# A change to a kernel

A Trainium2 kernel in raw Bass. Each change is traced through the code before it is run; then its result is given, and at the end why.

## The inputs

From the reference program:

~~~python
kernel_name = 'mk_gnn_resnorm_d4_gnn_r16_839b92'
~~~

The reference program's inputs, by name, type and shape:

~~~text
x: float32 [6250, 256]
src: int32 [106250]
dst: int32 [106250]
edge_weight: float32 [106250]
L0_gnn_w_self: float32 [256, 256]
L0_gnn_w_neigh: float32 [256, 256]
L1_gnn_W1: float32 [3, 256, 256]
L1_gnn_b1: float32 [3, 256]
L1_gnn_W2: float32 [3, 256, 256]
L1_gnn_b2: float32 [3, 256]
L1_gnn_eps: float32 [3]
L1_gnn_gamma: float32 [3, 256]
L1_gnn_beta: float32 [3, 256]
L2_gnn_W_gc: float32 [256, 256]
L2_gnn_b_gc: float32 [256]
L2_gnn_W_res: float32 [256, 256]
L2_gnn_b_res: float32 [256]
L2_gnn_Wg: float32 [256, 64]
L2_gnn_bg: float32 [64]
L2_gnn_w1: float32 [64, 256, 512]
L2_gnn_b1: float32 [64, 512]
L2_gnn_w2: float32 [64, 512, 256]
L2_gnn_b2: float32 [64, 256]
L2_gnn_gamma: float32 [256]
L2_gnn_beta: float32 [256]
L3_gnn_weight: float32 [256, 256]
L3_gnn_learnable_diag: float32 [256]
L3_gnn_bias: float32 [256]
~~~

## The kernel

This version passes the check below. Parts that the changes do not touch are left out, as marked.

~~~python
import itertools
import concourse.bass as bass
from concourse import mybir
from contextlib import ExitStack
N = 6250
E = 106250
D = 256
P = 128
NT = -(-N // P)
LAST = N - (NT - 1) * P
NPAD = NT * P
QT = 4
NQ = -(-NT // QT)
QW = QT * D
# ... lines 15 to 24 left out
PASSES = 6
# ... lines 26 to 29 left out
HID = 512
CAP = 1024
MB = 4
MC = -(-((2 * N + (P - 1) * NE) // P) // MB) * MB
# ... lines 34 to 37 left out
def general(nc, ctx, a, out, PS):
    f32, i32, u32, bf16 = mybir.dt.float32, mybir.dt.int32, mybir.dt.uint32, mybir.dt.bfloat16
    ALU, ACT, AX = mybir.AluOpType, mybir.ActivationFunctionType, mybir.AxisListType
    DS = bass.DynSlice
# ... lines 42 to 44 left out
    def sem(name):
        s = ctx.enter_context(nc.semaphore(f"general_{name}"))
        numbers.append(s.num)
        return s
# ... lines 49 to 55 left out
    X = sb("X", NT * D)
    Hb = sb("Hb", NT * D)
    ACC = sb("ACC", NT * D)
    ring = sb("ring", 4 * QW)
    pick = sb("pick", 2 * QW)
    REC = sb("REC", NCH * 4)
    TTS = [sb(f"TT{b}", NCH, i32) for b in range(2)]
    WA = sb("WA", 2 * 2 * D)
    VEC = sb("VEC", 4 * D)
# ... lines 65 to 91 left out
    ET = TTS[0][:, 0:MC]
    def bank(b, w=512, off=0):
        return PS[:, b * 512 + off:b * 512 + off + w]
    Z = ring[:, 0:2 * QW]
# ... lines 96 to 100 left out
    s_lot = [sem(f"record_lot{j}_loaded") for j in range(2)]
# ... lines 102 to 114 left out
    s_dve = sem("vector_steps")
# ... lines 116 to 159 left out
    s_wl = [sem(f"expert_weights{j}_loaded") for j in range(MB)]
    s_xl = [sem(f"expert_rows{j}_loaded") for j in range(MB)]
# ... lines 162 to 166 left out
    s_yc = sem("expert_outputs_copied")
# ... lines 168 to 193 left out
    GW = NT * NE
    LOG, OH1, OH2, MM = (Hb[:, n * GW:(n + 1) * GW] for n in range(4))
    W1B = [Hb[:, j * 2048:j * 2048 + 1024] for j in range(MB)]
    W2B = [Hb[:, j * 2048 + 1024:j * 2048 + 2048] for j in range(MB)]
    HT = [Hb[:, 8192 + j * 512:8704 + j * 512] for j in range(MB)]
    B1T0 = 10240
    B1T = Hb[:, B1T0:B1T0 + 256]
    B2B = [Hb[:, 10496 + j * 256:10752 + j * 256] for j in range(MB)]
    XSB, XTB, YB = ([ring[:, (m * MB + j) * 256:(m * MB + j + 1) * 256] for j in range(MB)] for m in range(3))
# ... lines 203 to 208 left out
    def wait(e, s, value):
        e.wait_ge(s, value)
        if not isinstance(value, int):
            e.sem_inc(s_idle, 1)
    class Steps:
        def __init__(self, e, s):
            self.e, self.s, self.at, self.n, self.alone = e, s, 0, 0, False
        def link(self, ins):
            ins.then_inc(self.s, 1)
            self.at = self.at + 1
            self.n += 1
            wait(self.e, self.s, self.at) if self.alone else self.e.wait_ge(self.s, self.at)
            self.alone = False
# ... lines 222 to 235 left out
        last = NT - (NQ - 1) * QT
# ... lines 237 to 256 left out
    def load_values(e, row, c, w, most):
        return nc.values_load_multi_w_load_instructions(
            row[0:1, c:c + w] if fixed(c) else row[0:1, DS(c, w)], engines=(e.engine,), min_val=0, max_val=most,
            skip_runtime_bounds_check_because="the row's numbers are clamped where it is made")[1]
# ... lines 261 to 278 left out
    w1_rows = a["L2_gnn_w1"].rearrange("e d h -> (e d) h")
    w2_rows = a["L2_gnn_w2"].rearrange("e h d -> (e h) d")
    SQ = VEC[:, 0:D]
# ... lines 282 to 301 left out
    def expert_products(pe):
        mm = nc.tensor.matmul
# ... lines 304 to 325 left out
        def hidden(g, j, c):
            pe.wait_ge(s_xt, c + 1)
            pe.wait_ge(s_wl[j], g * 48 + 48)
# ... lines 329 to 335 left out
        def output(j, c):
            pe.wait_ge(s_g, c + 1)
            if not (fixed(c) and c == 0):
                pe.wait_ge(s_yc, c)
            for m in range(4):
                mm(bank(1, D), HT[j][:, m * P:(m + 1) * P], W2B[j][:, m * D:(m + 1) * D], start=m == 0, stop=False)
            mm(bank(1, D), ones[0:1, :], B2B[j][0:1, :], start=False, stop=True).then_inc(s_y, 1)
# ... lines 343 to 361 left out
    def expert_scalar(act, S, normalise):
        fn = nc.scalar.activation
# ... lines 364 to 370 left out
        fn(B1T, bank(2, 4 * NE), ACT.Copy).then_inc(s_b1c, 1)
        act.wait_ge(s_b1c, 1)
        for g, j, c in chunks(act):
            if j == 0:
                experts = load_values(act, ET, c, MB, NE - 1)
            wait(act, s_h, c + 1)
            if not (fixed(c) and c < MB):
                wait(act, s_y, c - (MB - 1))
# ... lines 379 to 382 left out
        for q, nt, _ in groups(act):
            wait(act, s_cen, q + 1)
            if not (fixed(q) and q == 0):
                wait(act, s_bnm, q + 1)
            fn(Z[:, 0:nt * D], part(ACC, q, nt), ACT.Square).then_inc(s_csq, 1)
# ... lines 388 to 391 left out
    def expert_vector(dve, V, statistics):
# ... lines 393 to 422 left out
        v.tensor_scalar(nchb[0:NE, :], ones[0:NE, :], col[0:NE, 1:2], float(P), ALU.mult, ALU.mult).then_inc(s_route, 1)
# ... lines 424 to 455 left out
        for g, j, c in chunks(dve):
# ... lines 457 to 461 left out
            v.tensor_copy(YB[j], bank(1, D)).then_inc(s_yc, 1)
# ... lines 463 to 477 left out
        v.tensor_scalar(VEC[:, 2 * D:3 * D], bank(1, D), 1.0 / N, LN_EPS, ALU.mult, ALU.add).then_inc(s_bns, 1)
# ... lines 479 to 490 left out
    def general_sp(sp):
# ... lines 492 to 527 left out
        sp.dma_start(X[0:LAST, (NT - 1) * D:NT * D], a["x"][(NT - 1) * P:N, :]).then_inc(s_x, 16)
# ... lines 529 to 536 left out
        def store_rows(k):
            for q, nt, _ in groups(sp):
                src = Z[:, QW:QW + nt * D] if k == 3 else part(Hb if k in (1, 2) else X, q, nt)
                sp.wait_ge(s_fin, q + NQ * k + 1)
                if k == PASSES - 1 and fixed(q) and q == NQ - 1:
                    sp.dma_start(out[(NT - 1) * P:N, :], src[0:LAST, :]).then_inc(s_out, 16)
# ... lines 543 to 546 left out
        for k in range(4):
            store_rows(k)
            weights(k + 1)
            if k == 0:
                sp.wait_ge(s_pos[1], 1)
                sp.dma_start(pend, Hb[:, 8 * EW:12 * EW]).then_inc(s_pend, 16)
            if k == 1:
                xz = xs_dram[0:MC * P, :].rearrange("(p r) d -> p r d", p=P)
                for r in range(0, MC, NT):
                    w = min(NT, MC - r)
                    sp.dma_start(xz[:, r:r + w, :], VEC[:, 3 * D:4 * D].unsqueeze(1).broadcast_to((P, w, D))).then_inc(s_zero, 16)
# ... lines 558 to 560 left out
        def store_outputs(j, c):
            rows = ys_dram[c * P:(c + 1) * P, :] if fixed(c) else ys_dram[DS(c * P, P), :]
            sp.dma_start(rows, YB[j]).then_inc(s_ys[j], 16)
        for g, j, c in chunks(sp):
# ... lines 565 to 569 left out
            sp.dma_start(XSB[j], xs_dram[c * P:(c + 1) * P, :] if fixed(c) else xs_dram[DS(c * P, P), :]).then_inc(s_xl[j], 16)
            if not (fixed(g) and g == 0):
                sp.wait_ge(s_yc, c - (MB - 1))
                store_outputs(j, c - MB)
            sp.dma_start(W1B[j].rearrange("p (k n) -> p k n", k=2),
                         w1_rows[DS(e * D, D), :].rearrange("(k p) n -> p k n", p=P)).then_inc(s_wl[j], 16)
            sp.dma_start(W2B[j].rearrange("p (k n) -> p k n", k=4),
                         w2_rows[DS(e * HID, HID), :].rearrange("(k p) n -> p k n", p=P)).then_inc(s_wl[j], 16)
            sp.dma_start(B2B[j][0:1, :], a["L2_gnn_b2"][DS(e, 1), :]).then_inc(s_wl[j], 16)
        for j in range(MB):
            sp.wait_ge(s_yc, MC - MB + j + 1)
# ... lines 581 to 593 left out
    def general_pool(pool):
# ... lines 595 to 613 left out
        def scatter_half(i, h):
            wait(pool, s_staged, i * 2 + h + 1)
# ... lines 616 to 623 left out
        def lot_round(k, i):
            r = i * 2 + sum(LOTS[:k])
            for b in range(2):
                if not (fixed(r) and r == 0):
                    wait(pool, s_win[b], (i + sum(LOTS[:k]) // 2) * (16 * ROUND))
                src = pend[:, (r + b) * W:(r + b + 1) * W] if fixed(r) else pend[:, DS((r + b) * W, W)]
                pool.dma_start(LOT[:, b * W:(b + 1) * W], src).then_inc(s_lot[b], 16)
            for b in range(2):
                wait(pool, s_lot[b], (i + sum(LOTS[:k]) // 2) * 16 + 16)
# ... lines 633 to 641 left out
        def gather_half(k, i, h, first):
            n = i * 2 + NH * k + h
            wait(pool, s_stage, n + 1)
            if not (first and k == 0):
                wait(pool, s_prod, n - 1)
# ... lines 647 to 650 left out
        def prepare(k, q, nt):
            if not (fixed(q) and q == 0):
                wait(pool, s_t, q + NQ * k)
# ... lines 654 to 670 left out
        for k in range(PASSES):
            if k == 5:
                expert_moves(pool, lot_rounds)
            if k:
                wait(pool, s_tab, 16 * NQ * k)
# ... lines 676 to 694 left out
        mm = nc.tensor.matmul
# ... lines 696 to 817 left out
    def general_act(act):
        S = Steps(act, s_act)
        fn = nc.scalar.activation
        def stage_scatter(i, h):
            if not (fixed(i) and i == 0):
                wait(act, s_scat[h], i * (16 * HALF))
# ... lines 824 to 826 left out
            fn(STG[:, h * HALF * 4:(h + 1) * HALF * 4], src, ACT.Copy).then_inc(s_staged, 1)
# ... lines 828 to 838 left out
        def stage_gather(k, i, h, first):
            if not (first and k == 0):
                wait(act, s_prod, i * 2 + NH * k + h - 1)
            c = i * ROUND + h * HALF
            src = RECV[:, c:c + HALF, 0] if fixed(c) else RECV[:, DS(c, HALF), 0]
            fn(IDX[:, h * HALF:(h + 1) * HALF], src, ACT.Copy).then_inc(s_stage, 1)
# ... lines 845 to 854 left out
        def normalise(key, q, nt, dst, second=0):
# ... lines 856 to 858 left out
            wait(act, s_rs, n)
# ... lines 860 to 895 left out
        def late(k, q, nt):
            if k in (0, 5):
                normalise(k, q, nt, part(X, q, nt)).then_inc(s_fin, 1)
            elif k < 4:
                normalise(k, q, nt, U).then_inc(s_ln, 1)
                if k == 3:
                    S.link(normalise(3, q, nt, part(X, q, nt), 1))
                    if not (fixed(q) and q == 0):
                        wait(act, s_tab, q * 16 + 16 * NQ * 3)
# ... lines 905 to 931 left out
    def general_dve(dve):
        V = Steps(dve, s_dve)
# ... lines 934 to 966 left out
        def chunk_tiles(V, b):
# ... lines 968 to 973 left out
            v.tensor_scalar(nchb[0:NT, :], ones[0:NT, :], col[0:NT, 1:2], float(P), ALU.mult, ALU.mult).then_inc(s_cnt[b], 1)
# ... lines 975 to 984 left out
        def slots(V, b, hi):
# ... lines 986 to 1041 left out
        def add_half(k, i, h, more=True):
# ... lines 1043 to 1046 left out
            for j, t in enumerate(at_tile):
# ... lines 1048 to 1052 left out
                v.tensor_tensor(ACC[:, DS(t, D)], ACC[:, DS(t, D)], PS[:, slot * D:(slot + 1) * D], ALU.add).then_inc(s_acc, 1)
# ... lines 1054 to 1081 left out
        def consume(k, q, nt):
            dve.wait_ge(s_mm, q + NQ * k + 1)
            if k == 4:
# ... lines 1085 to 1087 left out
                v.tensor_copy(at(Hb, q * (QT * NE), nt * NE), bank(6, nt * NE)).then_inc(s_lgc, 1)
# ... lines 1089 to 1105 left out
            if k in (1, 2, 3):
# ... lines 1107 to 1110 left out
                if k < 3:
                    v.tensor_scalar(part(Hb, q, nt), U[:, 0:nt * D], 0.0, None, ALU.max).then_inc(s_fin, 1)
# ... lines 1113 to 1167 left out
WT = 18
# ... lines 1169 to 1173 left out
GC = 3
GT = WT // GC
SLOTS = 9
MORE = 3
RING = (SLOTS + MORE) // GC
# ... lines 1179 to 1181 left out
DENSE = [t for t in range(NT - 2) if t * STORED // (NT - 2) != (t + 1) * STORED // (NT - 2)]
ND = len(DENSE)
DENSE_PASSES = (1, 2, 3, 4)
WEIGHTED = {0: DENSE[1:16:2], 5: sorted(DENSE[1::2] + DENSE[6:7])}
SPARSE = [[t for t in range(NT) if t not in (DENSE if k in DENSE_PASSES else WEIGHTED[k])] for k in range(PASSES)]
GROUPS = [GT * len(SPARSE[k]) for k in range(PASSES)]
GBASE = [sum(GROUPS[:k]) for k in range(PASSES + 1)]
DSTEPS = GT * (len(SPARSE[1]) - 2)
# ... lines 1190 to 1192 left out
BINNED = [(0, t) for t in DENSE] + [(1 if j < SORTED1 else 3, t) for j, t in enumerate(SPARSE[1])]
BIN_AT = [APART * i for i in range(ND)] + [3 + 11 * (i % SORTED1) for i in range(NT - ND)]
BUILT = [(0, t) for t in DENSE] + [(5, t) for t in WEIGHTED[5]]
PACE = GT * (NT - len(WEIGHTED[5])) // len(WEIGHTED[5]) - 1
# ... lines 1197 to 1208 left out
assert len(HEAD_AT) == HEAD
AW = max(b - a for a, b in zip(QB, QB[1:])) * P // 4
XB = sorted({b for a, e in zip(QB, QB[1:]) for b in (a, (a + e + 1) // 2)} | {NT})
XN = len(XB) - 1
XA = 3
XW = max(b - a for a, b in zip(XB, XB[1:])) * P
RP = 2 * D
HST = RP + 2
# ... lines 1217 to 1220 left out
RBG = -(-NT // 3)
BIN = 64
# ... lines 1223 to 1234 stand in the diff
def widened_at(k, e):
    i, x = divmod(e, XN)
# ... lines 1237 to 1243 left out
def _sequence(k):
    ends = [(GT * j + GT - 1, q, "sparse", j) for j, q in enumerate(SPARSE[k])]
    for i, q in enumerate(DENSE if k in DENSE_PASSES else WEIGHTED[k]):
# ... lines 1247 to 1250 left out
        if k in DENSE_PASSES:
            taken = {e for e, *_ in ends}
            last = next(e for e in itertools.count(last) if e % GT in (1, 3) and e not in taken)
        else:
            last += (2 - last) % GT
        ends.append((last, q, "dense" if k in DENSE_PASSES else "weighted", i))
    assert len({e for e, *_ in ends}) == NT
# ... lines 1258 to 1268 left out
    _p = len(RANKED) - 1
    RANKED.append(min(RANKED[-1] + 3, IN_ORDER[min(_p, NT) - 1] if _p else 0))
# ... lines 1271 to 1277 stand in the diff
    for _r in range(RBG):
        _stored = max(SEQ[_k - 1][PLACE[_k - 1][t]][0] for t in range(3 * _r, min(3 * _r + 3, NT))) + OFFSETS[_k - 1]["S"]
# ... lines 1280 to 1288 left out
assert NHG * HCH == NCH
ONES_AT = {4 + 2 * h: h for h in range(NHG)}
COUNT_AT = {g + 1: h for g, h in ONES_AT.items()}
assert max(COUNT_AT) < GROUPS[2]
# ... lines 1293 to 1299 left out
def gnn(nc, a, out):
# ... lines 1301 to 1303 left out
    DS = bass.DynSlice
    ctx = ExitStack()
    with ctx:
# ... lines 1307 to 1315 left out
        def sem(name):
            return fast.enter_context(nc.semaphore(name))
# ... lines 1318 to 1322 left out
        b5_dram = dram("bins_by_source", (P, 2 * NT * BC))
# ... lines 1324 to 1326 left out
        ys_dram = dram("expert_outputs", (MCR * P, D))
        a_dram = dram("dense_blocks", (ND, P, NT * P), u8)
        x2_dram = dram("second_outputs", (NPAD, D))
        base = -(-nc.sbuf_base // 32) * 32
        HH = sb("HH", 3 * NT * D)
        ACC, Hb, X = (HH[:, n * NT * D:(n + 1) * NT * D] for n in range(3))
        ring = sb("ring", 4 * QW)
        pick = sb("pick", 2 * QW + 64)
        more = sb("more", RING * GC * (HST + P) - 4 * QW - 2 * QW - 64)
        def rounded(name, at, cols):
            return nc.alloc_sbuf_tensor_at(name, [P, cols], f32r, offset=base + 4 * at)
        WIDE_AT = -(-PL // 8) * 8
        BB = -(-(WIDE_AT + XA * XW) // 8) * 8
        PLANES = rounded("plane_rows", 0, PL)
        WIDE = rounded("wide_blocks", WIDE_AT, XA * XW)
# ... lines 1342 to 1349 stand in the diff
        TU = sb("TU", 2 * D)
        HN = sb("HN", HNB * RP)
        HS = sb("HS", 2 * D)
# ... lines 1353 to 1375 left out
        IM = sb("IM", NE)
        lanei = sb("lanei", 1)
        trib = sb("trib", P, bf16)
# ... lines 1379 to 1384 stand in the diff
        assert MC + 2 * MCR + NE <= 2 * D
        nchb, trii, onesl, real = TM1[:, 0:P], TM1[:, P:2 * P], TZ[:, 0:P], tri[:, LAST:LAST + 1]
        s_const = sem("constants_made")
# ... lines 1388 to 1393 left out
        s_r = [sem(f"tile_edges{j}_loaded") for j in range(4)]
# ... lines 1395 to 1402 left out
        s_raw = [sem(f"bins_of_tile{j}_loaded") for j in range(2)]
# ... lines 1404 to 1406 left out
        s_cmp = sem("tiles_compacted")
        s_dve = sem("vector_steps")
# ... lines 1409 to 1420 left out
        s_xr = [sem(f"first_outputs{j}_loaded") for j in range(3)]
# ... lines 1422 to 1424 left out
        s_al = [sem(f"dense_part{j}_loaded") for j in range(QA)]
        s_ax = sem("dense_parts_widened")
        s_dq = sem("dense_parts_done")
        s_rl = [sem(f"plane_rows{j}_loaded") for j in range(3)]
# ... lines 1429 to 1432 left out
        s_hs = [sem(f"own_rows{j}_loaded") for j in range(2)]
        s_acc = [sem(f"second_outputs{j}_loaded") for j in range(len(ACC_PARTS) - 1)]
# ... lines 1435 to 1462 left out
        s_rk = sem("rank_products_done")
        s_pr = sem("tiles_routed")
# ... lines 1465 to 1471 stand in the diff
        s_here_w = sem("experts_whose_weights_are_here")
        s_w1 = sem("first_weights_copied")
# ... lines 1474 to 1476 left out
        s_yc = sem("expert_outputs_copied_and_one")
# ... lines 1478 to 1490 left out
        def bank(b, w=512, off=0):
            return PS[:, b * 512 + off:b * 512 + off + w]
# ... lines 1493 to 1502 left out
        AB = [HH[:, AB_AT + j * AW:AB_AT + (j + 1) * AW].bitcast(u8) for j in range(QA)]
        FE = [HH[:, AB_AT - (j + 1) * D:AB_AT - j * D] for j in range(2)]
        XR = [HH[:, AB_AT - (j + 3) * D:AB_AT - (j + 2) * D] for j in range(3)]
# ... lines 1506 to 1509 left out
        def ecols(n, dt=f32):
            v = HH[:, HB + n * EW:HB + (n + 1) * EW]
            return v.bitcast(dt) if dt != f32 else v
        HB = BB + 2 * NT * BC + 8 * WT + 3 * WT + 5 * WT // 2 + 2 * NT * (WT + 1) + 2 * NT + WT * BC * 5 // 2 + 8 * BC
        SRCI, OHI = ecols(0, i32), ecols(2, i32)
        SHI, SLO = ecols(1), ecols(0)
        assert HB + 3 * EW <= AB_AT
        spot, limit = [0], [PL]
        def scratch(cols, dt=f32):
            v = HH[:, spot[0]:spot[0] + cols]
# ... lines 1520 to 1551 left out
        OHC = OHCU[:, WT * P // 2:WT * P // 2 + WT * BC // 2].bitcast(bf16).rearrange("p (k c) -> p k c", k=WT)
# ... lines 1553 to 1557 left out
        MVFR = scratch(WT * BC * 5 // 2)
        MVF = MVFR.bitcast(bf16).rearrange("p (k f c) -> p k f c", f=5, c=BC)
        RANKS = MVFR[:, 0:WT * NT].rearrange("p (k s) -> p k s", k=WT)
        BINS = [scratch(4 * BC).rearrange("p (f c) -> p f c", f=4) for _ in range(2)]
        S0 = BB
        ENDS = HH[:, S0 + NCH * 4:S0 + NCH * 4 + 8].bitcast(i32)
        ENDH = HH[:, S0 + NCH * 4 + 8:S0 + NCH * 4 + 16]
        GE = HH[:, S0 + NCH * 4 + 16:S0 + NCH * 4 + 16 + ENDB * NT].rearrange("p (b t) -> p b t", b=ENDB)
        PADW = 173
        PADT = [HH[:, S0 + NCH * 4 + 512 + n * PADW:S0 + NCH * 4 + 512 + (n + 1) * PADW].bitcast(i32) for n in range(2)]
        GROW = HH[:, S0 + NCH * 4 + 1024:S0 + NCH * 4 + 1024 + P].bitcast(i32)
        GLT = HH[:, S0 + NCH * 4 + 1024 + P:S0 + NCH * 4 + 1024 + 2 * P]
        RIDX = HH[:, S0 + NCH * 4 + 1536:S0 + NCH * 4 + 1537].bitcast(u32)
        LIM = HH[:, S0 + NCH * 4 + 1537:S0 + NCH * 4 + 1538]
        SLOT = ring[:, 0:SLOTS * RS].rearrange("p (j d) -> p j d", d=RS)
        def slot_row(k, slot, lo, w):
            if k in DENSE_PASSES:
                return SLOTR[:, slot * HST + lo:slot * HST + lo + w]
            return SLOT[:, slot, lo:lo + w] if slot < SLOTS else more[:, (slot - SLOTS) * D + lo:(slot - SLOTS) * D + lo + w]
        def slot_pick(k, slot):
# ... lines 1578 to 1580 left out
            return pick[:, slot * P:(slot + 1) * P] if slot < SLOTS else more[:, at_more:at_more + P]
        CEN = [ring[:, 8 * D + j * D:9 * D + j * D] for j in range(4)]
        CSQ = [pick[:, j * D:(j + 1) * D] for j in range(4)]
        BROW = [pick[:, QW + j * D:QW + (j + 1) * D] for j in range(2)]
        BU = [ring[:, j * QW:(j + 1) * QW] for j in range(2)]
        BST, BMV, BSM = ([ring[:, 8 * D + j * 64 + lo:8 * D + j * 64 + lo + w] for j in range(2)] for lo, w in ((0, 24), (24, 8), (32, 16)))
        GW = NT * NE
# ... lines 1588 to 1592 left out
        RANKI, LANEI = (scratch(2 * NT, i32) for _ in range(2))
        LT, TOP, OFFB = scratch(NE), scratch(NE), scratch(NE // 2, bf16)
        RMUL = scratch(3 * 2 * NE)
# ... lines 1596 to 1611 stand in the diff
        CMV = HN[:, 0:3 * BC * WT].bitcast(bf16).rearrange("p (k f c) -> p k f c", f=6, c=WT)
        spot[0] = 0
        def packing(cols, dt=f32):
# ... lines 1615 to 1617 left out
        COC = packing(BC * WT // 2, bf16).rearrange("p (k c) -> p k c", c=WT)
        FLD = packing(3 * BC, bf16).rearrange("p (f k) -> p f k", f=6)
        LANE, COLUMN = packing(BC // 2, bf16), packing(BC // 2, bf16)
        PI = [packing(BC, i32) for _ in range(4)]
        POWN, PAT, PREST = (packing(BC) for _ in range(3))
        assert spot[0] <= NCH
        OWN5 = HH[:, BB + 2 * NT * BC + NCH:BB + 2 * NT * BC + NCH + NT * BC]
        RT = ring[:, GW:GW + 4 * NT]
        IDXC = ring[:, GW + 8 * NT:GW + 8 * NT + P].bitcast(u32)
        GI = ring[:, GW + 6 * NT:GW + 8 * NT].bitcast(u32)
        SQ = VEC[:, 0:D]
        def wait(e, s, value):
            e.wait_ge(s, value)
            if not isinstance(value, int):
                e.sem_inc(s_idle, 1)
        class Steps:
            def __init__(self, e, s):
                self.e, self.s, self.at, self.n, self.alone = e, s, 0, 0, False
            def link(self, ins):
                ins.then_inc(self.s, 1)
                self.at = self.at + 1
                self.n += 1
                wait(self.e, self.s, self.at) if self.alone else self.e.wait_ge(self.s, self.at)
                self.alone = False
            def loop(self, start, end, per):
# ... lines 1643 to 1646 left out
                assert self.n - n == per, (self.n - n, per)
# ... lines 1648 to 1650 left out
        def chunks(e):
            for c in range(MCR):
# ... lines 1653 to 1655 left out
        def at(buf, c, w=1):
            return buf[:, c:c + w] if fixed(c) else buf[:, DS(c, w)]
        def load_values(e, row, c, w, most):
            return nc.values_load_multi_w_load_instructions(
                row[0:1, c:c + w] if fixed(c) else row[0:1, DS(c, w)], engines=(e.engine,), min_val=0, max_val=most,
                skip_runtime_bounds_check_because="the row's numbers are clamped where it is made")[1]
        def bounded(e, row, c, w, most):
            return [e.value_load(row[0:1, n:n + 1], min_val=1, max_val=most) for n in range(c, c + w)]
# ... lines 1664 to 1784 left out
        w1_rows = a["L2_gnn_w1"].rearrange("e d h -> (e d) h")
        w2_rows = a["L2_gnn_w2"].rearrange("e h d -> (e h) d")
# ... lines 1787 to 1800 left out
        def _(sp):
# ... lines 1802 to 1845 left out
            for d0 in range(0, NT, 7):
                starts = load_values(sp, STI, d0, 7, FLEN - CAPT)
                for d in range(d0, d0 + 7):
                    if d >= 4:
                        sp.wait_ge(s_r[d % 4], 16 * (d // 4))
                    sp.dma_start(R[:, d], frows[:, DS(starts[d - d0], CAPT)].rearrange("f (p j) -> p f j", p=P)).then_inc(s_r[d % 4], 16)
                if d0 == 0:
                    sp.dma_start(tiles(X0[:, 0:(NT - 1) * D], NT - 1),
                                 a["x"][0:(NT - 1) * P, :].rearrange("(t p) d -> p t d", p=P)).then_inc(s_x, 16)
                    sp.dma_start(X0[0:LAST, (NT - 1) * D:NT * D], a["x"][(NT - 1) * P:N, :]).then_inc(s_x, 16)
# ... lines 1856 to 1858 left out
            def store_row(k, p):
# ... lines 1860 to 1868 left out
                sp.dma_start(out[q * P:q * P + n, :], tile(Hb, q)[0:n, :]).then_inc(s_out, 16)
# ... lines 1870 to 1917 left out
            for k in range(5):
# ... lines 1919 to 1928 left out
                for g in range(STEPS[k]):
# ... lines 1930 to 1941 left out
                    for name, p in events(k, g):
                        if name == "O" and k == 4:
# ... lines 1944 to 1946 left out
                        if name == "F" and k == 4:
                            store_row(k, p)
                        if name == "N" and k == 3:
# ... lines 1950 to 1960 left out
            sp.dma_start(B1R, a["L2_gnn_b1"]).then_inc(s_b1, 16)
            def load_bins(to, t, j):
# ... lines 1963 to 1983 stand in the diff
                    sp.dma_start(B5L, b5_dram).then_inc(s_b5l, 16)
                if e in (10, 20, 30, 40):
                    lo, hi = NT * (e - 10) // 40, NT * e // 40
                    sp.wait_ge(s_route, 4)
                    sp.dma_start(tiles(X[:, lo * D:hi * D], hi - lo),
                                 feats_dram[lo * P:hi * P, :].rearrange("(t p) d -> p t d", p=P)).then_inc(s_xf, 16)
            for e in (NE - 2, NE - 1):
# ... lines 1991 to 1999 stand in the diff
            sp.dma_start(VEC[:, 0:D], a["L2_gnn_gamma"].partition_broadcast(P)).then_inc(s_bnv, 16)
            sp.dma_start(VEC[:, D:2 * D], a["L2_gnn_beta"].partition_broadcast(P)).then_inc(s_bnv, 16)
# ... lines 2002 to 2006 left out
            for g in range(STEPS[5]):
# ... lines 2008 to 2013 left out
                for name, p in events(5, g):
                    if name == "N":
# ... lines 2016 to 2027 left out
        def _(pool):
            imprecise = dict(allow_small_or_imprecise_dtypes=True)
# ... lines 2030 to 2071 left out
            pool.wait_ge(s_idx, 1)
            for c in range(MCR):
                if c >= MB:
                    pool.wait_ge(s_et, c - (MB - 1))
                pool.indirect_dma_start(XSB[c % MB], None, x2_dram,
                                        bass.IndirectOffsetOnAxis(ap=IDXC[:, c:c + 1], axis=0)).then_inc(s_xl[c % MB], 16)
            pool.wait_ge(s_route, 4)
            for j in range(MB):
                pool.wait_ge(s_ys[j], 16 * (MCR // MB))
# ... lines 2081 to 2086 left out
            pool.wait_ge(s_cmp, len(SPARSE[5]))
# ... lines 2088 to 2098 left out
        def _(pe):
# ... lines 2100 to 2296 left out
            def one_pass(k):
                for g in range(STEPS[k]):
# ... lines 2299 to 2315 left out
                    for name, p in events(k, g):
# ... lines 2317 to 2324 left out
                        if name == "G":
# ... lines 2326 to 2342 left out
            for n in range(2 * NT):
# ... lines 2344 to 2346 left out
                mm(bank(1, P), OHHI[:, n * P:(n + 1) * P], c, start=n == 0, stop=n == 2 * NT - 1, skip_group_check=True).then_inc(s_inv, 1)
# ... lines 2348 to 2358 left out
            def expert_hidden(j, c):
                pe.wait_ge(s_xt, c + 1)
                pe.wait_ge(s_w1, c + 1)
                if not (fixed(c) and c < MB):
                    pe.wait_ge(s_g, c - (MB - 1))
                for m in range(4):
                    for b in range(2):
                        last = mm(bank(3 + j, P, m * P), W1S[c % 2][:, b * HID + m * P:b * HID + (m + 1) * P],
                                  XTB[j][:, b * P:(b + 1) * P], start=b == 0, stop=b == 1)
                last.then_inc(s_h, 1)
            def expert_output(j, c, w):
                pe.wait_ge(s_g, c + 1)
# ... lines 2371 to 2377 stand in the diff
                    pe.wait_ge(s_cp, 2 * i + 2)
                    if i:
                        pe.wait_ge(s_cmp, i)
                    for k in range(BC):
                        last = mm(bank(7, 2 * CW, 64), COL[:, k, :], CMV[:, k, :, :], start=k == 0, stop=k == BC - 1)
                    last.then_inc(s_cpp, 1)
            expert_transposes(0, 0, 0)
# ... lines 2385 to 2391 stand in the diff
                if not (fixed(c) and c == 0):
                    expert_output((j + MB - 1) % MB, c - 1, before)
                before = slots[j]
                for i, n in compaction(c):
                    compact(i, n)
            expert_output((MCR - 1) % MB, MCR - 1, before)
# ... lines 2398 to 2426 left out
        def _(act):
# ... lines 2428 to 2430 left out
            for m in range(2):
                last = fn(WA[:, m * 512:(m + 1) * 512], bank(3 + m), ACT.Copy)
# ... lines 2433 to 2443 left out
            def operand(p):
# ... lines 2445 to 2449 left out
                fn(TZ[:, :], sums, ACT.Copy).then_inc(s_z, 1)
            def copy_transposes(k, q):
# ... lines 2452 to 2458 left out
                fn(TZT[:, 0:w], bank(2, w), ACT.Copy).then_inc(s_zt, 1)
# ... lines 2460 to 2481 left out
            def gate_copy(p):
# ... lines 2483 to 2485 left out
                fn(TM1[:, :], bank(3, D), ACT.Copy).then_inc(s_gatec, 1)
            def block_copies(u, n):
                for pos in places(n - 12, APART) if BUILT[u][0] == 0 else ():
# ... lines 2489 to 2494 left out
                    fn(AST[u % 2][:, m * 512:m * 512 + w], bank(5 + f % 2, w), ACT.Copy).then_inc(s_be, 1)
                for pos in weighted_places(u, n - 2) if weighted(u) is not None else ():
# ... lines 2497 to 2501 left out
                    fn(AW32[f % OWN][:, 0:w], bank(weighted_bank(u, pos), w), ACT.Copy).then_inc(s_bwe, 1)
            def keep_bins(b):
# ... lines 2504 to 2513 left out
                fn(B5[:, :, t, BC - 1:BC], new[:, :, BC - 1:BC], ACT.Copy).then_inc(s_bin, 1)
# ... lines 2515 to 2552 left out
            def widen(k, e):
# ... lines 2554 to 2562 left out
                fn(WIDE[:, e % XA * XW:e % XA * XW + w], AB[n % QA][:, lo:lo + w], ACT.Copy).then_inc(s_ax, 1)
            def one_pass(k):
                for g in range(STEPS[k]):
# ... lines 2566 to 2577 left out
                    for name, p in events(k, g):
                        if name == "Z" and k == 0:
                            operand(p)
                        if name == "T":
# ... lines 2582 to 2586 left out
                        if name in ("Q", "Q2"):
                            root(k, p, name == "Q2")
                        if name == "N":
                            normalise(k, p)
                        if name == "GT":
# ... lines 2592 to 2602 left out
            fn(B1T, bank(2, 4 * NE), ACT.Copy).then_inc(s_b1c, 1)
            act.wait_ge(s_b1c, 1)
            def expert_copy_in(j, c):
# ... lines 2606 to 2608 left out
                fn(XTB[j], bank(0, D), ACT.Copy).then_inc(s_xt, 1)
            def store_outputs(c):
                act.wait_ge(s_yc, c + 2)
# ... lines 2612 to 2621 stand in the diff
            first_weights(0)
            first_weights(1)
            expert_copy_in(0, 0)
            for g, j, c in chunks(act):
                if c < MCR - 1:
                    expert_copy_in((j + 1) % MB, c + 1)
                wait(act, s_h, c + 1)
                if not (fixed(c) and c < MB):
                    wait(act, s_y, c - (MB - 1))
                e = needs[c] - 1
                for m in range(4):
                    last = fn(HT[j][:, m * P:(m + 1) * P], bank(3 + j, P, m * P), ACT.Gelu, bias=Hb[:, DS(e + (B1T0 + m * NE), 1)])
                last.then_inc(s_g, 1)
                if (c + 2) % MB == 0 and c + 2 < MCR:
                    chunk_values(c + 2)
                if c + 2 < MCR:
# ... lines 2638 to 2640 left out
            for c in range(MCR - 3, MCR):
# ... lines 2642 to 2668 left out
        def _(dve):
# ... lines 2670 to 2679 left out
            v.tensor_tensor(GE, iota[:, 0:NT].unsqueeze(1).broadcast_to((P, ENDB, NT)),
                            ENDH[:, 0:ENDB].unsqueeze(2).broadcast_to((P, ENDB, NT)), ALU.is_gt).then_inc(s_setup, 1)
# ... lines 2682 to 2711 left out
            def sort_into_bins(b, n):
# ... lines 2713 to 2768 left out
                if n == 7:
# ... lines 2770 to 2772 left out
                    v.tensor_tensor(MVF, OHC.unsqueeze(2).broadcast_to((P, WT, 5, BC)),
                                    FLDP.rearrange("p f k -> p k f").unsqueeze(3).broadcast_to((P, WT, 5, BC)), ALU.mult).then_inc(s_bd, 1)
# ... lines 2775 to 2792 left out
            def block_build(u, n):
                of, t = BUILT[u]
                v_ = weighted(u)
                if of == 5 and n == 2:
# ... lines 2797 to 2808 left out
                    v.tensor_copy(bins[:, 3, :], raw[:, BC:2 * BC]).then_inc(s_un, 1)
# ... lines 2810 to 2831 left out
            def compact(i, n):
# ... lines 2833 to 2863 left out
                if n == 2:
# ... lines 2865 to 2867 left out
                    v.tensor_tensor(CMV, COC.unsqueeze(2).broadcast_to((P, BC, 6, WT)),
                                    FLD.rearrange("p f k -> p k f").unsqueeze(3).broadcast_to((P, BC, 6, WT)), ALU.mult).then_inc(s_cp, 1)
                if n == 5:
# ... lines 2871 to 2878 left out
                    v.scalar_tensor_tensor(IDX5[:, c], PREST[:, 0:WT], float(P), moved(0), ALU.mult, ALU.add).then_inc(s_cmp, 1)
# ... lines 2880 to 2885 left out
            def one_hot(g):
# ... lines 2887 to 2892 left out
                v.tensor_tensor(OHH, LANES1[:, 0:NT].unsqueeze(1).broadcast_to((P, HCH, NT)),
                                SHIP.unsqueeze(2).broadcast_to((P, HCH, NT)), ALU.is_equal).then_inc(s_oh, 1)
# ... lines 2895 to 3115 left out
            def block_constants():
                v.tensor_scalar(iota1[:, 0:P], iota[:, :], 1.0, None, ALU.add)
                V.link(v.tensor_scalar(iota1[:, P:2 * P], iota[:, :], float(P + 1), None, ALU.add))
                v.tensor_copy(iota1b, iota1)
                V.link(v.memset(UP, 0.0))
                v.memset(UP[BIN:P, 0:1], float(P))
                V.link(v.memset(UP[0:BIN, 1:2], float(P)))
# ... lines 3123 to 3135 left out
            v.tensor_copy(onesl, real.broadcast_to((P, P)))
            v.tensor_copy(CNT[:, 0:NE], earlier(NT)).then_inc(s_route, 1)
            dve.wait_ge(s_rk, 1)
            V.link(v.tensor_scalar(coli[0:NE, 0:1], bank(7, 1)[0:NE, :], float(CAP), float(P - 1), ALU.min, ALU.add))
# ... lines 3140 to 3142 left out
            v.tensor_scalar(OKAY, RANK, float(CAP), None, ALU.is_lt)
# ... lines 3144 to 3149 left out
            v.tensor_scalar(pick[0:NE, P:MC], iota[0:NE, 0:MC - P], float(P), col[0:NE, 2:3], ALU.add, ALU.is_ge).then_inc(s_gap, 1)
# ... lines 3151 to 3153 left out
            for s in range(2):
                last = v.tensor_tensor(g3(LOOK[s]), g3(OHS[s]), OFFB.unsqueeze(1).broadcast_to((P, NT, NE)), ALU.mult)
# ... lines 3156 to 3159 left out
            V.link(v.tensor_tensor(SELC, SELC, RANKI, ALU.add))
            V.link(v.scalar_tensor_tensor(CHUNK, SELC, 1.0, OKAY, ALU.add, ALU.mult))
            V.link(v.tensor_scalar(CHUNK, CHUNK, -1.0, None, ALU.add))
# ... lines 3163 to 3169 stand in the diff
            V.link(v.tensor_scalar(col[0:1, 5:6], bank(7, 1, 256 + MCR)[0:1, :], float(NE), None, ALU.not_equal))
            V.link(v.tensor_tensor(col[0:1, 6:7], col[0:1, 6:7], col[0:1, 5:6], ALU.add))
            v.tensor_scalar(FLAG[0:1, :], col[0:1, 6:7], 1.0, None, ALU.min).then_inc(s_flag, 1)
            v.scalar_tensor_tensor(SELC, SELC, float(P), LANE5, ALU.mult, ALU.add).then_inc(s_route, 1)
            lane_one_hots(lanes_at(STEPS[4]))
            for n in range(2 * NT):
                if n >= OHN:
# ... lines 3177 to 3184 stand in the diff
            V.link(v.tensor_tensor(G12[:, NT:2 * NT], G12[:, 0:NT], RT[:, 0:NT], ALU.mult))
            dve.wait_ge(s_route, 3)
            for s in range(2):
                c = slice(s * NT, (s + 1) * NT)
                v.tensor_tensor(G12[:, c], G12[:, c], pairs(OKAY)[:, :, s], ALU.mult)
                last = v.scalar_tensor_tensor(GI[:, c], pairs(SELC)[:, :, s], float(MCR * P - 1), pairs(OKAY)[:, :, s], ALU.min, ALU.mult)
            last.then_inc(s_route, 1)
            dve.wait_ge(s_prod, group(5, 0))
            dve.wait_ge(s_b1t, 1)
            v.tensor_copy(COLUMNS, iota[:, :])
            v.tensor_scalar(LANES, iota[:, :], 1.0, None, ALU.add).then_inc(s_yc, 1)
# ... lines 3196 to 3208 stand in the diff
                    dve.wait_ge(s_acc[ACC_PARTS.index(t)], 16)
                dve.wait_ge(s_slot[n % 8], combine_count(n))
                if n:
                    dve.wait_ge(s_cu, n)
                v.scalar_tensor_tensor(tile(ACC, t), ring[:, n % 8 * D:(n % 8 + 1) * D], G12[:, s * NT + t:s * NT + t + 1], tile(ACC, t),
# ... lines 3214 to 3225 left out
            V.link(v.tensor_scalar(mean, bank(0, D), 1.0 / N, None, ALU.mult))
            V.link(v.tensor_tensor(square, mean, mean, ALU.mult))
            V.link(v.scalar_tensor_tensor(square, bank(1, D), 1.0 / N, square, ALU.mult, ALU.subtract))
# ... lines 3229 to 3264 left out
            dve.wait_ge(s_cmp, len(SPARSE[5]))
# ... lines 3266 to 3295 left out
~~~

## The check

Each version is built for the chip and then run in the instruction-level simulator with its race detector on. The run must end, and the outputs must be finite and agree with the reference within bounds. A version can fail by a data race, a semaphore race, a deadlock, NaN or inf, wrong values, a read of memory that it has not written, or a refusal by the build. The simulator fills memory that was never written with NaN and refuses most reads of bytes that still belong to an earlier tile.

## Change 1, to the kernel above

~~~diff
--- before.py
+++ after.py
@@ -1223,12 +1223,13 @@
 BC = 26
 STOREB = 21
 MCR = 120
+WBUF = 8
 PACK_AT = [1 + 25 * i // 8 for i in range(len(SPARSE[5]))]
 LASTB = {0: 26, 5: 7 + PACE}
 OFFSETS = [dict(Z=1, T=2, L=3, A=4, F=5, Q=6, F2=7, N=8, R=9, S=10)] + \
     [dict(O=-1, Z=1, T=2, H=3, L=4, F=5, Q=6, F2=7, R=8, S=9)] * 2 + \
     [dict(O=-1, Z=1, T=2, H=3, L=4, X=4, F=5, Q=6, F2=7, Q2=8, F3=9, N=9, R=10, S=11)] + \
-    [dict(O=-1, Z=1, T=2, L=3, F=4, GT=5, G=6, LG=7), dict(Z=1, T=2, L=3, F=4, Q=5, F2=6, N=7)]
+    [dict(O=-1, Z=1, T=2, L=4, F=5, GT=6, G=8, LG=9), dict(Z=1, T=2, L=3, F=4, Q=5, F2=6, N=7)]
 STEPS = [GROUPS[k] + max(9, *OFFSETS[k].values()) for k in range(PASSES)]
 def dense_step(b):
     return (b - HEAD) * DSTEPS // (ND * NT - HEAD) if b >= HEAD else -1
@@ -1271,7 +1272,7 @@
 ROUNDS = len(RANKED) - 1
 OHN = 24
 PAIRS = 6
-ACC_PARTS = [0, 7, 21, NT]
+ACC_PARTS = [0, 7, 16, NT]
 REBUILD = [{} for _ in range(PASSES + 1)]
 for _k in range(1, 5):
     _at = 0
@@ -1342,8 +1343,10 @@
         SLOTR = rounded("slot_rows", 3 * NT * D, RING * GC * HST)
         PICKR = rounded("slot_picks", 3 * NT * D + RING * GC * HST, RING * GC * P)
         REC = sb("REC", NCH * 4)
+        wv_at = -(-nc.sbuf_base // 32) * 32
         WA = sb("WA", 2 * 2 * D)
         VEC = sb("VEC", 4 * D)
+        assert nc.sbuf_base == wv_at + 4 * WBUF * D
         TZ = sb("TZ", D)
         TZT = sb("TZT", 2 * D)
         TM1 = sb("TM1", D)
@@ -1379,6 +1382,7 @@
         onesb = sb("onesb", P, bf16)
         G12 = sb("G12", 2 * NT)
         ET = TZT[:, 0:MC].bitcast(i32)
+        WV = nc.alloc_sbuf_tensor_at("expert_second_biases", [P, WBUF * D], f32, offset=wv_at)
         SLOTW, SLOTB = (TZT[:, MC + n * MCR:MC + (n + 1) * MCR].bitcast(i32) for n in range(2))
         DONE_AT = TZT[:, MC + 2 * MCR:MC + 2 * MCR + NE].bitcast(i32)
         NEED = TZ[:, P:P + MCR].bitcast(i32)
@@ -1465,7 +1469,7 @@
         s_ohc = sem("chunk_one_hots_built")
         s_inv = sem("rows_of_chunks_summed")
         s_idx = sem("rows_of_chunks_made")
-        s_wl = [sem(f"expert_weights{j}_loaded") for j in range(MB)]
+        s_wl = [sem(f"expert_weights{j}_loaded") for j in range(WBUF)]
         s_xl = [pool_sem(f"expert_rows{j}_gathered") for j in range(MB)]
         s_et = sem("expert_inputs_transposed")
         s_xt = sem("expert_transposes_copied")
@@ -1596,16 +1600,17 @@
         OHLO, OHHI = (HH[:, n * NT * P:(n + 1) * NT * P].bitcast(bf16) for n in range(2))
         OHC5 = pick[:, 512:512 + OHN * P // 2].bitcast(bf16)
         LOOK = [Hb[:, n * GW // 2:(n + 1) * GW // 2].bitcast(bf16) for n in range(2)]
-        W1B = [Hb[:, j * 2048:j * 2048 + 1024] for j in range(MB)]
-        W2B = [Hb[:, j * 2048 + 1024:j * 2048 + 2048] for j in range(MB)]
+        W_AT = NT * D - 4 * 2048
+        W1B, W2B = ([HH[:, W_AT + j * 2048 + h * 1024:W_AT + j * 2048 + (h + 1) * 1024] for j in range(WBUF)] for h in range(2))
+        assert ACC_PARTS[2] * D <= W_AT
         HT = [Hb[:, 8192 + j * 512:8704 + j * 512] for j in range(MB)]
         W1S = [Hb[:, 10496 + j * 1024:10496 + (j + 1) * 1024] for j in range(2)]
         B1T0 = 10240
         B1T = Hb[:, B1T0:B1T0 + 256]
-        B2B = [more[:, j * 256:(j + 1) * 256] for j in range(MB)]
+        B2B = [WV[:, j * D:(j + 1) * D] for j in range(WBUF)]
         XSB, XTB, YB = ([ring[:, (m * MB + j) * 256:(m * MB + j + 1) * 256] for j in range(MB)] for m in range(3))
         B1R = pick[0:NE, 0:HID]
-        B5L = HH[:, 21 * D:21 * D + 2 * NT * BC]
+        B5L = HH[:, 0:2 * NT * BC]
         CRAW = B5L.rearrange("p (f s c) -> p f s c", f=2, s=NT)
         COL = pick[:, 0:BC * P // 2].bitcast(bf16).rearrange("p (k m) -> p k m", k=BC)
         LANES, COLUMNS = (pick[:, (BC + j) * P // 2:(BC + j + 1) * P // 2].bitcast(bf16) for j in range(2))
@@ -1963,21 +1968,23 @@
                 sp.dma_start(to.rearrange("p (f c) -> p f c", f=2),
                              b5_dram.rearrange("p (f s c) -> p f s c", f=2, s=NT)[:, :, t, :]).then_inc(s_raw[j], 16)
             def weights_here(e):
-                sp.wait_ge(s_wl[e % MB], 48 * (e // MB + 1))
+                sp.wait_ge(s_wl[e % WBUF], 48 * (e // WBUF + 1))
                 sp.sem_inc(s_here_w, 1)
             for e in range(NE):
-                j = e % MB
-                if e >= MB and j == 0:
-                    finished = bounded(sp, DONE_AT, e - MB + 1, MB, MCR + 1)
+                j = (e + WBUF // 2) % WBUF
+                if e >= WBUF and e % MB == 0:
+                    finished = bounded(sp, DONE_AT, e - WBUF + 1, MB, MCR + 1)
                 if e >= 2:
                     weights_here(e - 2)
-                if e >= MB:
-                    wait(sp, s_yc, finished[j])
+                if e == 4:
+                    sp.wait_ge(s_inv, 2 * NT)
+                if e >= WBUF:
+                    wait(sp, s_yc, finished[e % MB])
                 sp.dma_start(W1B[j].rearrange("p (k n) -> p k n", k=2),
-                             w1_rows[e * D:(e + 1) * D, :].rearrange("(k p) n -> p k n", p=P)).then_inc(s_wl[j], 16)
+                             w1_rows[e * D:(e + 1) * D, :].rearrange("(k p) n -> p k n", p=P)).then_inc(s_wl[e % WBUF], 16)
                 sp.dma_start(W2B[j].rearrange("p (k n) -> p k n", k=4),
-                             w2_rows[e * HID:(e + 1) * HID, :].rearrange("(k p) n -> p k n", p=P)).then_inc(s_wl[j], 16)
-                sp.dma_start(B2B[j], a["L2_gnn_b2"][e:e + 1, :].broadcast_to((P, D))).then_inc(s_wl[j], 16)
+                             w2_rows[e * HID:(e + 1) * HID, :].rearrange("(k p) n -> p k n", p=P)).then_inc(s_wl[e % WBUF], 16)
+                sp.dma_start(B2B[j], a["L2_gnn_b2"][e:e + 1, :].broadcast_to((P, D))).then_inc(s_wl[e % WBUF], 16)
                 if e == 0:
                     sp.wait_ge(s_b5, 16)
                     sp.wait_ge(s_inv, 2 * NT)
@@ -1991,9 +1998,10 @@
                 weights_here(e)
             for j in range(HNB):
                 sp.wait_ge(s_hn[j], rows_stored(j, 5 * NT))
+            sp.wait_ge(s_cmp, len(SPARSE[5]))
             for j, (lo, hi) in enumerate(zip(ACC_PARTS, ACC_PARTS[1:])):
                 if hi == NT:
-                    sp.wait_ge(s_cmp, len(SPARSE[5]))
+                    sp.wait_ge(s_yc, MCR + 1)
                 sp.dma_start(tiles(ACC[:, lo * D:hi * D], hi - lo),
                              x2_dram[lo * P:hi * P, :].rearrange("(t p) d -> p t d", p=P)).then_inc(s_acc[j], 16)
             sp.wait_ge(s_u, nth(5, 0))
@@ -2371,7 +2379,7 @@
                 if c >= 2:
                     pe.wait_ge(s_yc, c)
                 for m in range(4):
-                    last = mm(bank(1 + c % 2, D), HT[j][:, m * P:(m + 1) * P], Hb[:, DS(w + (2 * HID + m * D), D)], start=m == 0, stop=m == 3)
+                    last = mm(bank(1 + c % 2, D), HT[j][:, m * P:(m + 1) * P], HH[:, DS(w + (W_AT + 2 * HID + m * D), D)], start=m == 0, stop=m == 3)
                 last.then_inc(s_y, 1)
             def compact(i, n):
                 if n == 4:
@@ -2385,7 +2393,7 @@
             pe.wait_ge(s_route, 3)
             for g, j, c in chunks(pe):
                 if j == 0:
-                    slots = load_values(pe, SLOTW, c, MB, (MB - 1) * 4 * HID)
+                    slots = load_values(pe, SLOTW, c, MB, (WBUF - 1) * 4 * HID)
                 if c < MCR - 1:
                     expert_transposes(g + (j == MB - 1), (j + 1) % MB, c + 1)
                 expert_hidden(j, c)
@@ -2612,10 +2620,10 @@
                 act.dma_start(ys_dram[c * P:(c + 1) * P, :], YB[c % MB]).then_inc(s_ys[c % MB], 16)
             def first_weights(c):
                 wait(act, s_here_w, needs[c])
-                fn(W1S[c % 2], Hb[:, DS(slots[c], 2 * HID)], ACT.Copy).then_inc(s_w1, 1)
+                fn(W1S[c % 2], HH[:, DS(slots[c] + W_AT, 2 * HID)], ACT.Copy).then_inc(s_w1, 1)
             def chunk_values(c):
                 needs.update(zip(range(c, c + MB), bounded(act, NEED, c, MB, NE)))
-                slots.update(zip(range(c, c + MB), load_values(act, SLOTW, c, MB, (MB - 1) * 4 * HID)))
+                slots.update(zip(range(c, c + MB), load_values(act, SLOTW, c, MB, (WBUF - 1) * 4 * HID)))
             needs, slots = {}, {}
             act.wait_ge(s_route, 3)
             chunk_values(0)
@@ -3163,7 +3171,8 @@
             dve.wait_ge(s_rk, 3)
             V.link(v.tensor_scalar(ET[0:1, :], bank(7, MC, 256)[0:1, :], float(NE - 1), None, ALU.min))
             V.link(v.tensor_scalar(DONE_AT[0:1, :], bank(7, NE, 64)[0:1, :], float(MCR), 1.0, ALU.min, ALU.add))
-            V.link(v.tensor_scalar(SLOTB[0:1, :], ET[0:1, 0:MCR], MB - 1, None, ALU.bitwise_and))
+            V.link(v.tensor_scalar(SLOTB[0:1, :], ET[0:1, 0:MCR], 0.0, float(WBUF // 2), ALU.add, ALU.add))
+            V.link(v.tensor_scalar(SLOTB[0:1, :], SLOTB[0:1, :], WBUF - 1, None, ALU.bitwise_and))
             v.tensor_scalar(NEED[0:1, :], ET[0:1, 0:MCR], 1.0, None, ALU.add)
             v.tensor_scalar(SLOTW[0:1, :], SLOTB[0:1, :], float(4 * HID), None, ALU.mult)
             V.link(v.tensor_scalar(SLOTB[0:1, :], SLOTB[0:1, :], float(D), None, ALU.mult))
@@ -3177,8 +3186,8 @@
                     dve.wait_ge(s_inv, n - OHN + 1)
                 v.tensor_scalar(OHC5[:, n % OHN * P:(n % OHN + 1) * P], iotab, CHUNK[:, n:n + 1], None, ALU.is_equal).then_inc(s_ohc, 1)
             dve.wait_ge(s_inv, 2 * NT)
-            V.link(v.tensor_copy(SQ[:, 0:P], bank(0, P)))
-            v.scalar_tensor_tensor(IDXC, bank(1, P), float(P), SQ[:, 0:P], ALU.mult, ALU.add).then_inc(s_idx, 1)
+            V.link(v.tensor_copy(ring[:, 15 * D:15 * D + P], bank(0, P)))
+            v.scalar_tensor_tensor(IDXC, bank(1, P), float(P), ring[:, 15 * D:15 * D + P], ALU.mult, ALU.add).then_inc(s_idx, 1)
             dve.wait_ge(s_exp, 1)
             V.link(v.tensor_scalar(G12[:, 0:NT], RT[:, 0:NT], 1.0, None, ALU.add))
             V.link(v.reciprocal(G12[:, 0:NT], G12[:, 0:NT]))
@@ -3196,13 +3205,13 @@
             dve.wait_ge(s_yc, 1)
             for g, j, c in chunks(dve):
                 if j == 0:
-                    slots = load_values(dve, SLOTB, c, MB, (MB - 1) * D)
+                    slots = load_values(dve, SLOTB, c, MB, (WBUF - 1) * D)
                 for i, n in compaction(c):
                     compact(i, n)
                 dve.wait_ge(s_y, c + 1)
                 if g:
                     dve.wait_ge(s_ys[j], g * 16)
-                v.tensor_tensor(YB[j], bank(1 + c % 2, D), more[:, DS(slots[j], D)], ALU.add).then_inc(s_yc, 1)
+                v.tensor_tensor(YB[j], bank(1 + c % 2, D), WV[:, DS(slots[j], D)], ALU.add).then_inc(s_yc, 1)
             for n in range(2 * NT):
                 t, s = n // 2, n % 2
                 if s == 0 and t in ACC_PARTS:
~~~

### Trace

1. Hunks in order.
   - `WBUF = 8`. In pass 4, `OFFSETS` moves L 3→4, F 4→5, GT 5→6, G 6→8 and LG 7→9.
   - `ACC_PARTS` becomes [0, 7, 16, 49].
   - `wv_at` and an assert are placed around `WA` and `VEC`, and `WV` aliases both.
   - `s_wl` grows from 4 to 8 semaphores.
   - `W1B`/`W2B` become eight buffers in `HH` from `W_AT`. `B2B` moves from `more` to `WV`, and `B5L` moves to `HH[:, 0:...]`.
   - SP weight loop: new slot formula, an `s_inv` wait at e == 4, and reuse distance 8.
   - ACC reload: `s_cmp` is waited before all parts, and `s_yc` before the last.
   - PE, ACT and DVE read dynamic slices of `HH` and `WV`, with new maxima.
   - `SLOTB` gets an add before its mask.
   - The IDXC temporary moves from `SQ` to `ring[:, 15*D:15*D+P]`.

2. Geometry. NT = 49 and D = 256, so each third of `HH` is 12544 columns. `W_AT` = 12544 − 8192 = 4352. Buffer j starts at 4352 + 2048j: j = 0..3 cover 4352..12544, the tail of ACC, and j = 4..7 cover 12544..20736, which is Hb[0:8192]. HT starts at Hb 8192, so it does not overlap. `ACC_PARTS[2] * D` = 4096 ≤ 4352 satisfies the assert. `B5L` is 2·49·26 = 2548 columns, 0..2548, clear of both weights and HT.

3. Slot agreement. SP uses `j = (e + WBUF // 2) % WBUF`: e = 0 → 4, e = 3 → 7, e = 4 → 0, e = 63 → 3. DVE adds 0.0 and 4.0 to int32 ET, links, then applies `bitwise_and` with 7 to int32 SLOTB. For e = 63, 67 & 7 = 3, which agrees. Arithmetic and bitwise ops are in separate instructions, and the values are small enough to be exact in fp32. `SLOTW` is slot·2048, at most 14336 = (WBUF−1)·4·HID; `SLOTB` is slot·256, at most 1792. ACT reads `slots[c] + W_AT` for 1024 columns. PE reads `w + W_AT + 1024 + m*256`, which is exactly W2B. DVE's largest end in WV is 2048, its width. These close.

4. Does a weight load enter the ACC tail while OHLO/OHHI are live? They fill HH 0..6272 and 6272..12544. The increment of `s_inv` is on the bank(1) product of each n. Matmuls complete in program order, as the Trainium skill's TensorE page states, so a count of 98 covers the OHLO products issued with them. The first load there is e = 4, after `sp.wait_ge(s_inv, 2 * NT)`. e = 0 already waits for the same count before loading B5L, so the new wait adds no cycle.

5. Could routing data read later, such as SELC or OKAY, lie under the new weights? They are read after `lane_one_hots` has started filling OHLO/OHHI, which span all of HH 0..12544. Data that had to survive that filling cannot be in the ACC tail. What matters is therefore compaction scratch written afterwards. OWN5 and the PADT family start at BB, above PL. The body of `packing` is left out, so its base is not settled by a printed line.

6. SP loop by hand.
   - e = 0..7 load freely. At e = 8, `bounded(sp, DONE_AT, 1, 4, ...)` gives finished[0] for expert 0, whose buffer 4 is reused; e = 9 takes DONE_AT[2], expert 1.
   - e = 60 reads DONE_AT[53:57], inside 64, and covers expert 52 onward.
   - `s_yc` starts at 1 and DONE_AT carries +1, so the wait means the expert's outputs have been added. That add follows PE's `s_y`, which follows the gelu and the W1S copy, so W1, W2 and bias reads are all over.
   - `s_wl[e % 8]` gains 48 per round. e is waited at iteration e+2 and the next loads on it come at e+8, so two rounds never mix.
   - Iteration e signals expert e−2 before waiting for expert e−8. The window is wider than the old one, so it adds no cycle.
   - Padding chunks clamp to expert 63, whose buffer 3 is never overwritten.

7. ACC reload. `s_cmp` precedes parts 0..7 and 7..16, which now contain B5L. Part 16..49 starts at column 4096 and waits `s_yc` ≥ 121; 1 + 120 increments reach that after the last chunk. Reads of the ACC-tail weights are then done, and every load was waited by `weights_here`. Compaction runs inside the chunk loop and does not depend on the reload, so there is no cycle. DVE waits at t in {0, 7, 16} through `ACC_PARTS.index(t)`, which fits three semaphores.

8. WV. WA and VEC are 4·256 columns each: 4096 + 4096 = 8192 bytes = 4·8·256, matching the assert if the base is 32-aligned, as the existing `base` expression treats it. Experts 0..3 use slots 4..7, which are VEC; experts 4..7 use WA.
   - SQ is VEC[:, 0:D], slot 4. Its printed use as the IDXC temporary has moved to ring 3840..3968. IDXC is ring 3528..3656, GI ends at 3528 and YB at 3072, so the printed neighbours are clear. The link orders write before read.
   - Gamma and beta enter VEC[:, 0:2D] only after the ACC reload, thus after `s_yc` ≥ 121.
   - Would pass 5's own vectors or WA weights be loaded before the experts and be destroyed? The lines just before the B1R load, and those after beta, are left out. No printed line loads them early.
   - Pass 4 reads of VEC precede routing. Expert 0's W1B lands in Hb[0:1024], where LOOK lived already, so its unchanged guard must come after routing.

9. Pass 4 offsets. Sparse ends fall on e % 6 == 5 and dense on 1 or 3, so tiles are at least 2 steps apart. L of one tile can now share a step with T of the next. Passes 1 to 3, with the same placement, already have T=2 and L=4, so that sharing of a step exists there. G at 8 can meet GT of the next tile at 6 + 2. If PE issues GT(next) first, the copy into the single buffer TM1 must wait for G of the earlier tile; arrival of GT no longer implies it. `gate_copy` has three lines left out before its copy, room for such a wait, but not printed. If it is there, PE's later G does not depend on the next copy, so no cycle forms. STEPS[4] stays GROUPS + 9 and LG = 9 fits.

10. Semaphores: four more against the 256 on the core, of which some are reserved; the total cannot be formed from the printed lines. Weight DMA destinations stay 128-partition SBUF, and matmul and activation operands remain fp32 SBUF slices. No operand rule is broken.

11. Weighing. No printed line yields a certain fault. The risks are the unseen TM1 wait (race), pass 5's weights under WV (wrong values or race), and compaction scratch. The riskiest new access, weights in the ACC tail, closes on `sp.wait_ge(s_inv, 2 * NT)` before and `sp.wait_ge(s_yc, MCR + 1)` after. The forecast is a pass, with a data race as the main alternative.

Verdict before the run: it passes the check (chance of passing: 68 in 100).

### Result

The version passed the check. It also gave the right result on a Trainium2 chip.

## Why change 1 passed

A near version failed with a data race:

~~~text
RaceCondition: Single-core race (core 0)
WRITE(VEC) without proper synchronization with prior op WRITE(expert_second_biases_53) that updates expert_weights0_loaded to 48, but this WRITE only waited on expert_weights0_loaded >= 0. The prior op is SDMA packets on HWDGE queue of SP (qSPDynamicHW) engines 0,1,2,3,4,5,6,7,8,9,10,11,12,13,14,15 (#1241 on engine 0).
Prior Instruction I-3068 :  SP DMACopy out=[dt.float32@expert_second_biases_53_set+1024:[[2048, 128], [1, 256]]] in=[dt.float32@in_L2_gnn_b2_set:[[0, 128], [1, 256]]] queue=qSPDynamicHW mode=Copy oob_is_err=True cce_op=AluOpType.bypass single_packet=False ant_dge_precooked=True  update:S[expert_weights0_loaded]+=16
[cut]
~~~

From that version to this one:

~~~diff
--- before.py
+++ after.py
@@ -3187,6 +3187,6 @@
                 v.tensor_scalar(OHC5[:, n % OHN * P:(n % OHN + 1) * P], iotab, CHUNK[:, n:n + 1], None, ALU.is_equal).then_inc(s_ohc, 1)
             dve.wait_ge(s_inv, 2 * NT)
-            V.link(v.tensor_copy(SQ[:, 0:P], bank(0, P)))
-            v.scalar_tensor_tensor(IDXC, bank(1, P), float(P), SQ[:, 0:P], ALU.mult, ALU.add).then_inc(s_idx, 1)
+            V.link(v.tensor_copy(ring[:, 15 * D:15 * D + P], bank(0, P)))
+            v.scalar_tensor_tensor(IDXC, bank(1, P), float(P), ring[:, 15 * D:15 * D + P], ALU.mult, ALU.add).then_inc(s_idx, 1)
             dve.wait_ge(s_exp, 1)
             V.link(v.tensor_scalar(G12[:, 0:NT], RT[:, 0:NT], 1.0, None, ALU.add))
~~~

The tightest place is `WV`, which lies over `WA` and `VEC`. Expert 0 takes slot (0 + 4) % 8 = 4, so `B2B[4]` is `WV` columns 1024 to 1279, which are `VEC[:, 0:D]`, the bytes of `SQ`. SP issues that load at e = 0 before its own `sp.wait_ge(s_inv, 2 * NT)`, and DVE waits on no weight semaphore before making `IDXC`.

The near version still copied `bank(0, P)` into `SQ[:, 0:P]` there. Its message names the load (`expert_second_biases_53_set+1024`, from `in_L2_gnn_b2_set`, updating `expert_weights0_loaded`) and a `WRITE(VEC)` that waited only for `>= 0`. The cut message does not print the second instruction, but the two versions differ in two lines only, of which that `tensor_copy` alone writes `VEC`, and with it moved the run passes.

The passing line `V.link(v.tensor_copy(ring[:, 15 * D:15 * D + P], bank(0, P)))` puts the temporary in ring columns 3840 to 3967, clear of `YB` (ends at 3072) and `IDXC` (3528 to 3655). In the kernel before the change `B2B` lay in `more`, so `SQ` and the biases shared no bytes.

The rule comes from code and message: a DMA issued by SP and an engine's instruction that write the same bytes under different names need a wait between them, or different bytes.

The trace in hindsight. The forecast was right. Step 8 decided it: it placed experts 0 to 3 in `VEC`, identified `SQ` as slot 4, and closed on the temporary's move to ring 3840..3968. It did not say that the load at e = 0 is unordered with DVE; the near version's message supplies that. Step 11 ranked the ACC tail as riskiest, whereas the near version broke in `VEC`.

Step 5 rested on the unprinted base of `packing`, step 8 on unprinted early loads and an unprinted guard, step 9 on the lines missing from `gate_copy`, and step 10 on an unseen semaphore total. The pass settles these doubts for the simulated run: no race on `TM1` or under `WV`, and the semaphores fit the build. The chip run also gave the right result.

To carry over. When new buffers are laid over old ones under another name, list every remaining user of the old names, temporaries included, and find the wait that orders each with the first load into the new buffer.
